# A change to a kernel

A Trainium2 kernel in raw Bass. Each change is traced through the code before it is run; then its result is given, and at the end why.

## The inputs

The reference program's inputs, by name, type and shape:

~~~text
x: float32 [16, 512, 640]
ctx_2048: float32 [16, 512, 1024]
L0_xattn_to_q_w: float32 [640, 640]
L0_xattn_to_k_w: float32 [1024, 640]
L0_xattn_to_v_w: float32 [1024, 640]
L0_xattn_to_k_object_w: float32 [1024, 640]
L0_xattn_to_v_object_w: float32 [1024, 640]
L0_xattn_to_k_others_w: float32 [1024, 640]
L0_xattn_to_v_others_w: float32 [1024, 640]
L0_xattn_to_k_ip_w: float32 [1024, 640]
L0_xattn_to_v_ip_w: float32 [1024, 640]
L0_xattn_to_out_w: float32 [640, 640]
L0_xattn_to_out_b: float32 [640]
~~~

## The kernel

This version passes the check below. Parts that the changes do not touch are left out, as marked.

~~~python
import math
from collections import namedtuple
from contextlib import ExitStack
import concourse.bass as bass
from concourse import mybir
ALU = mybir.AluOpType
ACT = mybir.ActivationFunctionType
AX_X = mybir.AxisListType.X
F32 = mybir.dt.float32
F32R = mybir.dt.float32r
BATCH = 16
TOK = 512
CH = 640
CTX = 1024
HD = 32
P = 128
QC = CH // P
CC = CTX // P
HPU = P // HD
N_TXT, N_OBJ, N_OTH = 77, 4, 4
SMALL = N_TXT + N_OBJ + N_OTH
REST = P - SMALL
GROUPS = 4
SCALE = float(HD) ** -0.5
HI, LO = 0, 1
PASSES = ((HI, HI), (HI, LO), (LO, HI))
IPN = TOK - SMALL + 1
REST_B = 8
RUN_LIST = ([("txt", 0), ("txt", 1), ("txt", 2), ("txt", 3), ("ip", 0), ("ip", 1), ("rest", 0), ("ip", 2), ("ip", 3),
             ("rest", 1)] + [("ip", b) for b in range(4, BATCH)])
RUNS = len(RUN_LIST)
TXT_BATCHES = ((0, 5), (5, 10), (10, 13), (13, 16))
TXT_ROWS = ((0, 384), (384, 768), (768, 1024), (1024, 1232))
LAST_TXT = 3
S_AFTER = {1: 0, 2: 1, 4: 2, 5: 3}
S_COLS = CH // 2
N_SM = BATCH * N_OBJ
SM = N_OBJ + N_OTH
KR = 5
K_COLS = SM + IPN
def v_tiles(n):
    return [(a, min(P, n - a)) for a in range(0, n, P)]
UNITS = BATCH * QC
QKR = 4
VR = 3
OR = 2
HR = 9
PR = 6
STEPS = 8
QT = TOK // P
KT = TOK // P
PAIRS = HPU * QT // 2
ITEMS = HPU * KT
DUOS = ITEMS // 2
ROWS_S = 3 * HD
TURN = 2 * GROUPS * HPU
ROWS_ST = ROWS_S + 2 * GROUPS
BLOCKS = ((HI, HI), (LO, HI), (HI, LO))
IP = GROUPS - 1
PARTS = ((0, HPU // 2), (HPU // 2, HPU))
PAIRS_UPTO = [2 * to for _, to in PARTS]
PRODUCTS = QC * len(PASSES)
Q_AHEAD = {5: (4, 8), 7: (11, 13)}
Q_BEHIND = {4: (0, 4), 5: (8, 11), 7: (13, 15)}
X_STEPS = {0: (0,), 1: (1,), 2: (2,), 3: (3,), 4: (4,)}
X_EARLY = 3
Y_LAG = 9
Y_AHEAD = {1: (0, 5), 3: (10, 15)}
Y_BEHIND = {1: (5, 10)}
FIRST = 4
LAST = UNITS - QC
LATE = UNITS - 2
Y_LATE = {k: (2 * k, min(2 * k + 2, PRODUCTS)) for k in range(STEPS)}
Attention = namedtuple("Attention", "sync_ops pool_ops pe_ops act_ops dve_ops wq wq_raw xs x_raw s_ps st_ps om_ps "
                                    "from_run_before from_values_weights from_values")
SyncOps = namedtuple("SyncOps", "load_rows pack_queries first_keys first_values rest")
PoolOps = namedtuple("PoolOps", "less_max rest")
PeOps = namedtuple("PeOps", "queries scores rest")
ActOps = namedtuple("ActOps", "rows rest")
DveOps = namedtuple("DveOps", "set_rows keep_queries rows rest")
def attention(nc, d):
    def sem(name):
        return nc.alloc_semaphore(name)
    def at(name, shape, dt, offset):
        return nc.alloc_sbuf_tensor_at(name, shape, dt, offset=offset)
    def size(shape):
        return 4 * math.prod(shape[1:])
    def below(name, shape, dt):
        nonlocal top
        top -= size(shape)
        return at(name, shape, dt, top)
    def above(name, shape, dt):
        nonlocal low
        low += size(shape)
        return at(name, shape, dt, low - size(shape))
# ... lines 96 to 124 left out
    s_ps = nc.alloc_psum_tensor("s_ps", [P, 2, 2, 512], F32)
    st_ps = nc.alloc_psum_tensor("st_ps", [P, 2, 512], F32)
    om_ps = nc.alloc_psum_tensor("om_ps", [P, 2, 512], F32)
# ... lines 128 to 134 left out
    rows_in, rows_set = sem("rows_in"), sem("rows_set")
# ... lines 136 to 143 left out
    sm_sub = sem("sm_sub")
# ... lines 145 to 160 left out
    def unit(u):
        return 0 <= u < UNITS
    def use(u, ring):
        return u // ring + 1
    def pair_at(m, k):
        return (m - 1, k - 6) if k >= 6 else (m - 2, k + 2)
    def duo_at(m, k):
        return (m - 3, k - 6) if k >= 6 else (m - 4, k + 2)
    def transposed(u, duo):
        return s_ps[:, 0, :, :] if u >= LATE and duo % 2 else st_ps[:, :, :]
    def product_bank(w):
        return m_ps if w in (LAST - 1, UNITS - 1) or w < LAST else s_ps[:, 1 - (w - LAST) // 2, (w - LAST) % 2, :]
    def output_rows(w):
        return out[:, w % OR, :] if w < LAST else x_raw[:, w - LAST, :]
    def small_groups(h):
        s = small[:, QT * PARTS[h][0]:QT * PARTS[h][1], :]
        return s[:, :, 0:N_TXT], s[:, :, N_TXT:SMALL].rearrange("p w (g n) -> p w g n", g=2)
    def small_stats(tile, u, h):
        s = tile[:, u % VR, :, PARTS[h][0]:PARTS[h][1], :].rearrange("p g j t -> p (j t) g")
        return s[:, :, 0], s[:, :, 1:IP]
    def over_keys(stats, n):
        dims = len(stats.shape)
        return stats.unsqueeze(dims).to_broadcast([*stats.shape, n])
    small_rows = small[ROWS_S:ROWS_ST, :, :].rearrange("p w n -> p (w n)")[:, 0:TOK]
    def sync_ops(sp):
        def block_rows(u):
            return u // QC, slice(u % QC * P, (u % QC + 1) * P)
        def load_x(m, chunks):
            for c in chunks:
                if c < QC - 1:
                    sp.wait_ge(x_read, (m // QC - 1) * (QC - 1) + c + 1)
                else:
                    sp.wait_ge(q_acc, m)
                sp.dma_start(x_raw[:, c, :], d["xT"][m // QC, c * P:(c + 1) * P, :]).then_inc(x_in[c], 16)
        def pack_keys(u):
            r, (b, cols) = u % QKR, block_rows(u)
            if u >= QKR:
                sp.wait_ge(st_done, DUOS * (u - QKR + 1))
            for n, (_, part) in enumerate(BLOCKS):
                sp.dma_start(kpack[r][n * HD:(n + 1) * HD, :, :].bitcast(F32),
                             d["kT"][b, part, cols, :].rearrange("(j c) t -> c j t", c=HD)).then_inc(k_packed[r], 16)
        def pack_queries(u):
            r = u % QKR
            if u >= QKR:
                sp.wait_ge(st_done, DUOS * (u - QKR + 1))
            sp.wait_ge(q_lo, u + 1)
            for n, (part, _) in enumerate(BLOCKS):
                sp.dma_start(qpack[r][n * HD:(n + 1) * HD, :, :].bitcast(F32), q_out[:, part, :].bitcast(F32)).then_inc(q_packed[r], 16)
        def pack_lse(u):
            sp.wait_ge(lse_turned, u + 1)
            for b in range(QT):
                rows = qpack[u % QKR][ROWS_S:ROWS_ST, :, :].bitcast(F32).rearrange("c j (t b i) -> c j t b i", t=QT, b=QT)
                sp.dma_start(rows[:, :, :, b, :], lse_t[b * TURN:(b + 1) * TURN, :].bitcast(F32)
                             .rearrange("c (t i) -> c t i", t=QT)).then_inc(lse_packed[u % QKR], 16)
        def load_values(u):
            r, (b, cols) = u % VR, block_rows(u)
            if u >= VR:
                sp.wait_ge(pv_done, KT * (u - VR + 1))
            row = 0
            for g, n in (("txt", N_TXT), ("obj", N_OBJ), ("oth", N_OTH), ("rest", REST)):
                sp.dma_start(vt[r][row:row + n, 0, :], d[f"v_{g}_rows"][b * n:(b + 1) * n, cols]).then_inc(v_in[r], 16)
                row += n
            sp.dma_start(vt[r][:, 1:KT, :], d["v_ip_rows"][b, :, cols].rearrange("(t p) n -> p t n", p=P))\
                .then_inc(v_in[r], 16)
        def load_residual(w):
            b, rows = block_rows(w)
            if w >= OR:
                sp.wait_ge(y_out[w % OR], 16 * (use(w, OR) - 1))
            sp.dma_start(out[:, w % OR, :], d["xT"][b, rows, :]).then_inc(res_in[w % OR], 16)
        def store_output(w):
            b, rows = block_rows(w)
            sp.wait_ge(y_added, w + 1)
            sp.dma_start(d["yT"][b, rows, :], output_rows(w)).then_inc(y_out[w % OR] if w < LAST else y_last, 16)
        def load_last_residuals():
            sp.wait_ge(q_acc, UNITS)
            for w in range(LAST, UNITS):
                b, rows = block_rows(w)
                sp.dma_start(output_rows(w), d["xT"][b, rows, :]).then_inc(res_last[w - LAST], 16)
        def first_keys():
            pack_keys(0)
            pack_keys(1)
            pack_queries(2)
            pack_keys(2)
        def first_values():
            load_values(0)
            load_values(1)
            pack_lse(0)
        def load_rows():
            sp.dma_start(small_rows, d["group_rows"]).then_inc(rows_in, 16)
# ... lines 250 to 268 left out
        def rest():
            pack_queries(FIRST - 1)
            pack_keys(FIRST - 1)
            for m in range(FIRST, UNITS + Y_LAG):
                slot(m)
                if m == FIRST:
                    sp.dma_start(bias[:, :], d["bias"]).then_inc(const_in, 16)
                    for c in range(QC):
                        sp.dma_start(wo_raw[:, c, :], d["wo"][c * P:(c + 1) * P, :]).then_inc(wo_in[c], 16)
            for r in range(OR):
                sp.wait_ge(y_out[r], 16 * len(range(r, LAST, OR)))
            sp.wait_ge(y_last, 16 * QC)
        return SyncOps(load_rows, pack_queries, first_keys, first_values, rest)
    def pool_ops(pool):
        def split_wo(c):
            pool.wait_ge(wo_in[c], 16)
            nc.gpsimd.tensor_copy(wo[:, HI, c, :], wo_raw[:, c, :]).then_inc(w_hi, 1)
            pool.wait_ge(w_hi, c + 1)
            nc.gpsimd.tensor_tensor(wo[:, LO, c, :], wo_raw[:, c, :], wo[:, HI, c, :].bitcast(F32),
                                    ALU.subtract).then_inc(w_lo, 1)
        def split_x(m, c):
            pool.wait_ge(x_in[c], 16 * (m // QC))
            nc.gpsimd.tensor_copy(xs[:, HI, c, :], x_raw[:, c, :]).then_inc(x_hi, 1)
            pool.wait_ge(x_hi, m - QC + c + 1)
            nc.gpsimd.tensor_tensor(xs[:, LO, c, :], x_raw[:, c, :], xs[:, HI, c, :].bitcast(F32),
                                    ALU.subtract).then_inc(x_lo, 1)
        def less_max(u, h):
            txt, two = small_groups(h)
            m_txt, m_two = small_stats(negmax, u, h)
            pool.wait_ge(row_max, 4 * u + 2 * (h + 1))
            nc.gpsimd.tensor_tensor(txt, txt, over_keys(m_txt, N_TXT), ALU.add).then_inc(sm_sub, 1)
            nc.gpsimd.tensor_tensor(two, two, over_keys(m_two, N_OBJ), ALU.add).then_inc(sm_sub, 1)
        def slot(m):
            for k in range(STEPS):
                if k in (3, 6) and unit(m - 2):
                    less_max(m - 2, k // 6)
                if m % QC == 0 and unit(m):
                    for c in X_STEPS.get(k, ()):
                        split_x(m, c)
                if m == FIRST + 2 and k < QC:
                    split_wo(k)
        def rest():
            nc.gpsimd.tensor_copy(kpack[FIRST - 1][ROWS_S:ROWS_ST, :, :],
                                  kpack[0][ROWS_S:ROWS_ST, :, :].bitcast(F32)).then_inc(rows_set, 1)
            pool.wait_ge(rows_set, QKR)
            for m in range(FIRST, UNITS + Y_LAG):
                slot(m)
        return PoolOps(less_max, rest)
    def pe_ops(pe):
        def scores(u, p):
            j, t0, n, r = p // 2, 2 * (p % 2), PAIRS * u + p, u % QKR
            if p == 0:
                pe.wait_ge(q_packed[r], 16 * len(BLOCKS) * use(u, QKR))
                pe.wait_ge(k_packed[r], 16 * len(BLOCKS) * use(u, QKR))
            if n >= 2:
                pe.wait_ge(s_exp, n - 1)
            for z in range(2):
                t = t0 + z
                last = nc.tensor.matmul(s_ps[:, n % 2, z, :], qpack[r][0:ROWS_S, j, t * P:(t + 1) * P],
                                        kpack[r][0:ROWS_S, j, :], start=True, stop=True)
            last.then_inc(s_done, 1)
        def scores_t(u, duo):
            r, n = u % QKR, DUOS * u + duo
            if duo == 0:
                pe.wait_ge(lse_packed[r], 16 * QT * use(u, QKR))
                if u == FIRST - 1:
                    pe.wait_ge(rows_set, QKR)
            if u >= LATE and duo > 0:
# ... lines 337 to 341 left out
            for z in range(2):
                kt, j = (2 * duo + z) // HPU, (2 * duo + z) % HPU
                last = nc.tensor.matmul(transposed(u, duo)[:, z, :], kpack[r][0:ROWS_ST, j, kt * P:(kt + 1) * P],
                                        qpack[r][0:ROWS_ST, j, :], start=True, stop=True)
            last.then_inc(st_done, 1)
# ... lines 347 to 357 left out
        def queries(u, products):
            if products[0] == 0:
                if unit(u - Y_LAG):
                    pe.wait_ge(y_added, u - Y_LAG + 1)
                elif u > 0:
                    pe.wait_ge(q_lo, u)
            cols = slice(u % QC * P, (u % QC + 1) * P)
            for n in products:
                c, (pw, px) = n // len(PASSES), PASSES[n % len(PASSES)]
                if u > 0 and u % QC == 0 and n % len(PASSES) == 0:
                    pe.wait_ge(x_lo, u - QC + c + 1)
                last = nc.tensor.matmul(m_ps[:, :], wq[:, pw, c, cols], xs[:, px, c, :], start=(n == 0),
                                        stop=(n == PRODUCTS - 1))
                if u % QC == QC - 1 and n % len(PASSES) == len(PASSES) - 1 and c < QC - 1:
                    last.then_inc(x_read, 1)
            if products[-1] == PRODUCTS - 1:
                last.then_inc(q_acc, 1)
# ... lines 375 to 390 left out
        def output_upto_last(w):
            pe.wait_ge(o_lo, UNITS - 1)
            if w in (LAST + 2, LAST + 3):
                pe.wait_ge(p_done, DUOS * UNITS)
            if w == UNITS - 1:
                pe.wait_ge(y_added, LAST)
            for n in range(PRODUCTS - len(PASSES)):
                z, (pw, po) = n // len(PASSES), PASSES[n % len(PASSES)]
                nc.tensor.matmul(product_bank(w), wo[:, pw, z, (w - LAST) * P:(w - LAST + 1) * P],
                                 heads[:, (LAST + z) % HR, po, :], start=(n == 0), stop=False)
        def output_last(w):
            pe.wait_ge(o_lo, UNITS)
            for n, (pw, po) in enumerate(PASSES):
                last = nc.tensor.matmul(product_bank(w), wo[:, pw, QC - 1, (w - LAST) * P:(w - LAST + 1) * P],
                                        heads[:, (UNITS - 1) % HR, po, :], start=False, stop=(n == len(PASSES) - 1))
            last.then_inc(y_done, 1)
        def products_at(m, k, q_at, y_at):
            if k in q_at and unit(m):
                queries(m, range(*q_at[k]))
            if k in y_at and unit(m - Y_LAG):
                output(m - Y_LAG, range(*y_at[k]))
# ... lines 412 to 438 left out
        def rest():
            scores_t(0, 0)
            scores_t(0, 1)
            scores(FIRST - 2, 2)
            for m in range(FIRST, LATE + 4):
                slot(m)
            for m in range(LATE + 4, UNITS + 4):
                late_slot(m)
            for w in range(LAST + 1, UNITS):
                output_upto_last(w)
            for w in range(LAST, UNITS):
                output_last(w)
        return PeOps(queries, scores, rest)
    def act_ops(act):
        def prob(u, duo):
            x = 2 * duo
            act.wait_ge(st_done, DUOS * u + duo + 1)
            kt_done = KT * u + (x + 1 - PR) // HPU + 1
            if kt_done > 0:
                act.wait_ge(pv_done, kt_done)
            at = (ITEMS * u + x) % PR
            nc.scalar.activation(probs[:, at:at + 2, :], transposed(u, duo), ACT.Exp).then_inc(p_done, 1)
        def ip_sums(u, p):
            j, t0, n, r = p // 2, 2 * (p % 2), PAIRS * u + p, u % VR
            act.wait_ge(s_max, 2 * (n + 1))
            for z in range(2):
                t = t0 + z
                last = nc.scalar.activation(s_ps[:, n % 2, z, SMALL:TOK], s_ps[:, n % 2, z, SMALL:TOK], ACT.Exp,
                                            bias=negmax[:, r, IP, j, t:t + 1],
                                            accum_out=sums[:, r, IP, j, t:t + 1])
            last.then_inc(s_exp, 1)
        def small_exp(u, h):
            act.wait_ge(sm_sub, 4 * u + 2 * (h + 1))
            part = small[:, QT * PARTS[h][0]:QT * PARTS[h][1], :]
            nc.scalar.activation(part, part, ACT.Exp).then_inc(sm_exp, 1)
        def logs_of(u):
            act.wait_ge(sm_sum, 4 * u + 4)
            act.wait_ge(s_exp, PAIRS * (u + 1))
            if u > 0:
                act.wait_ge(lse_step, 3 * u)
            nc.scalar.activation(logs[:, :, :, :], sums[:, u % VR, :, :, :], ACT.Ln).then_inc(ln_done, 1)
        def slot(m):
            for k in range(STEPS):
                u, duo = duo_at(m, k)
                if unit(u):
                    prob(u, duo)
                rows(m, k)
        def rows(m, k):
            if k == 1 and unit(m - 3):
                logs_of(m - 3)
            u, p = pair_at(m, k)
            if unit(u):
                ip_sums(u, p)
            if k == 0 and unit(m - 3):
                small_exp(m - 3, 1)
            if k == 3 and unit(m - 2):
                small_exp(m - 2, 0)
        def rest():
            prob(0, 0)
            prob(0, 1)
            for m in range(FIRST, UNITS + Y_LAG):
                slot(m)
        return ActOps(rows, rest)
    def dve_ops(dve):
        def set_rows():
            dve.wait_ge(rows_in, 16)
            for r in range(QKR - 1):
                nc.vector.tensor_copy(kpack[r][ROWS_S:ROWS_ST, :, :],
                                      small_rows.unsqueeze(1).to_broadcast([2 * GROUPS, HPU, TOK])).then_inc(rows_set, 1)
        def pair_max(u, p):
            j, t0, n, r = p // 2, 2 * (p % 2), PAIRS * u + p, u % VR
            dve.wait_ge(s_done, n + 1)
            nc.vector.tensor_reduce(negmax[:, r, IP, j, t0:t0 + 2], s_ps[:, n % 2, :, SMALL:TOK], AX_X, ALU.max,
                                    negate=True).then_inc(s_max, 1)
            for h, (first, _) in enumerate(PARTS):
                if p == 2 * first and u > 0:
                    dve.wait_ge(sm_sum, 4 * (u - 1) + 2 + 2 * h)
            if n == 0:
                dve.wait_ge(rows_set, QKR - 1)
            w = j * QT + t0
            nc.vector.tensor_copy(small[:, w:w + 2, :], s_ps[:, n % 2, :, 0:SMALL]).then_inc(s_max, 1)
        def small_max(u, h):
            txt, two = small_groups(h)
            m_txt, m_two = small_stats(negmax, u, h)
            dve.wait_ge(s_max, 2 * PAIRS * u + 2 * PAIRS_UPTO[h])
            nc.vector.tensor_reduce(m_txt, txt, AX_X, ALU.max, negate=True).then_inc(row_max, 1)
            nc.vector.tensor_reduce(m_two, two, AX_X, ALU.max, negate=True).then_inc(row_max, 1)
        def small_sums(u, h):
            txt, two = small_groups(h)
            s_txt, s_two = small_stats(sums, u, h)
            dve.wait_ge(sm_exp, 2 * u + h + 1)
            nc.vector.tensor_reduce(s_txt, txt, AX_X, ALU.add).then_inc(sm_sum, 1)
            nc.vector.tensor_reduce(s_two, two, AX_X, ALU.add).then_inc(sm_sum, 1)
        def neg_lse(u):
            hi, lo = (neglse2[:, :, part, :, :].rearrange("p t g j -> p g j t") for part in (HI, LO))
            dve.wait_ge(ln_done, u + 1)
            nc.vector.tensor_tensor(neglse[:, :, :, :], negmax[:, u % VR, :, :, :], logs[:, :, :, :],
                                    ALU.subtract).then_inc(lse_step, 1)
            dve.wait_ge(lse_step, 3 * u + 1)
            nc.vector.tensor_copy(hi, neglse[:, :, :, :]).then_inc(lse_step, 1)
            dve.wait_ge(lse_step, 3 * u + 2)
            nc.vector.tensor_tensor(lo, neglse[:, :, :, :], hi.bitcast(F32), ALU.subtract).then_inc(lse_step, 1)
        def turn_lse(u):
            dve.wait_ge(lse_step, 3 * u + 3)
            if u > 0:
                dve.wait_ge(lse_packed[(u - 1) % QKR], 16 * QT * use(u - 1, QKR))
            nc.vector.transpose(lse_t[:, :].bitcast(F32).rearrange("c (t i) -> c t i", t=QT), neglse2[:, :, :, :, :].bitcast(F32).rearrange("p t a g j -> p t (a g j)")).then_inc(lse_turned, 1)
        def keep_queries(u):
            dve.wait_ge(q_acc, u + 1)
            if u > 0:
                dve.wait_ge(q_packed[(u - 1) % QKR], 16 * len(BLOCKS) * use(u - 1, QKR))
            nc.vector.tensor_scalar(q_out[:, HI, :], m_ps[:, :], SCALE, None, ALU.mult).then_inc(q_hi, 1)
            dve.wait_ge(q_hi, u + 1)
            nc.vector.scalar_tensor_tensor(out=q_out[:, LO, :], in0=m_ps[:, :], scalar=SCALE,
                                           in1=q_out[:, HI, :].bitcast(F32), op0=ALU.mult,
                                           op1=ALU.subtract).then_inc(q_lo, 1)
        def heads_hi(u):
            dve.wait_ge(pv_done, KT * (u + 1))
            if u >= HR:
                dve.wait_ge(y_done, (u - HR) // QC * QC + QC)
            nc.vector.tensor_copy(heads[:, u % HR, HI, :], o_ps[:, :]).then_inc(o_hi, 1)
        def heads_lo(u):
            dve.wait_ge(o_hi, u + 1)
            nc.vector.tensor_tensor(heads[:, u % HR, LO, :], o_ps[:, :], heads[:, u % HR, HI, :].bitcast(F32),
                                    ALU.subtract).then_inc(o_lo, 1)
        def add_output(w):
            if w == 0:
                dve.wait_ge(const_in, 16)
            dve.wait_ge(y_done, w + 1)
            if w < LAST:
                dve.wait_ge(res_in[w % OR], 16 * use(w, OR))
            else:
                dve.wait_ge(res_last[w - LAST], 16)
            nc.vector.scalar_tensor_tensor(out=output_rows(w), in0=product_bank(w),
                                           scalar=bias[:, w % QC:w % QC + 1], in1=output_rows(w),
                                           op0=ALU.add, op1=ALU.add).then_inc(y_added, 1)
        def slot(m):
            for k in range(STEPS):
                if k == 0 and unit(m - 5):
                    heads_hi(m - 5)
                    heads_lo(m - 5)
                row_work(m, k)
                if k == (3 if m < LATE + 4 else STEPS - 1) and unit(m - Y_LAG):
                    add_output(m - Y_LAG)
                if k == 4 and unit(m - 2):
                    small_sums(m - 2, 0)
        def row_work(m, k):
            u, p = pair_at(m, k)
            if unit(u):
                pair_max(u, p)
            if k == 0 and unit(m - 1) and m > FIRST:
                keep_queries(m - 1)
            if k == 1 and unit(m - 3):
# ... lines 592 to 597 left out
        def rows(m, k):
            row_work(m, k)
            if k == 4 and unit(m - 2):
                small_sums(m - 2, 0)
        def rest():
            keep_queries(FIRST - 1)
            for m in range(FIRST, UNITS + Y_LAG):
                slot(m)
        return DveOps(set_rows, keep_queries, rows, rest)
    return Attention(sync_ops, pool_ops, pe_ops, act_ops, dve_ops, wq, wq_raw, xs, x_raw, s_ps, st_ps, om_ps,
                     from_run_before, from_values_weights, from_values)
def project_context(nc, d):
    att = d["attention"] = attention(nc, d)
    wq, wq_raw, xs, x_raw = att.wq, att.wq_raw, att.xs, att.x_raw
    v_ps, k_ps, t_ps = att.s_ps, att.st_ps, att.om_ps
    with ExitStack() as ctx:
        def sb(name, shape, dt):
            return ctx.enter_context(nc.sbuf_tensor(name, shape, dt))
        def sem(name):
            return ctx.enter_context(nc.semaphore(name))
        def landing_sb(name, shape):
            base = -(-nc.sbuf_base // 32) * 32
            return sb(name, shape, F32R), nc.alloc_sbuf_tensor_at(f"{name}_raw", shape, F32, offset=base)
        def top_sb(name, shape, dt, room):
            return nc.alloc_sbuf_tensor_at(name, shape, dt, offset=nc.sbuf_usable_end // P * P - room)
        w_bytes, small_bytes, rows_bytes, eye_bytes = 2 * CC * CH * 4, CC * 2 * N_SM * 4, CH * 4, P * 4
        late = small_bytes + rows_bytes + eye_bytes
        w1 = top_sb("w_split1", [P, 2, CC, CH], F32R, late + w_bytes)
        w1_raw = top_sb("w_split1_raw", [P, 2, CC, CH], F32, late + w_bytes)
        c_small = top_sb("c_small", [P, CC, 2 * N_SM], F32, late)
        w2, w2_raw = landing_sb("w_split2", [P, 2, CC, CH])
        c1, c1_raw = landing_sb("ctx_split1", [P, 2, CC, IPN])
        k_out = sb("k_out", [P, KR, 2, K_COLS], F32R)
        k_small = sb("k_small", [P, 2, QC, 2 * N_SM], F32R)
        from_values_out = nc.sbuf_base
        v_out = sb("v_out", [P, 2, CH], F32)
        from_w0 = nc.sbuf_base
        w0, w0_raw = landing_sb("w_split0", [P, 2, CC, CH])
        from_c0 = nc.sbuf_base
        c0, c0_raw = landing_sb("ctx_split0", [P, 2, CC, IPN])
        assert from_values_out <= att.from_values and from_w0 <= att.from_values_weights and from_c0 <= att.from_run_before
        assert nc.sbuf_base <= nc.sbuf_usable_end // P * P - late - w_bytes
        w, w_raw = (w0, w1, w2), (w0_raw, w1_raw, w2_raw)
# ... lines 641 to 649 left out
        piece_hi, piece_lo = sem("piece_hi"), sem("piece_lo")
        k_acc, k_hi, k_lo, k_fill = sem("k_acc"), sem("k_hi"), sem("k_lo"), sem("k_fill")
        v_acc, v_sb = sem("v_acc"), sem("v_sb")
        s_acc, s_sb = sem("s_acc"), sem("s_sb")
        t_done, ks_hi, ks_lo = sem("t_done"), sem("ks_hi"), sem("ks_lo")
        k_stored = [sem(f"k_stored{r}") for r in range(KR)]
        v_stored = [sem(f"v_stored{r}") for r in range(2)]
        sv_stored = sem("sv_stored")
        W = {"k_txt": (0, 16), "v_ip": (0, 32), "v_txt": (1, 16), "v_sm0": (1, 48), "v_sm1": (1, 80),
             "k_sm0": (2, 32), "k_sm1": (2, 64), "k_ip": (2, 80)}
        def group_of(run):
            return RUN_LIST[run][0]
        def txt_tokens(run):
            (b0, b1), (v0, v1) = TXT_BATCHES[run], TXT_ROWS[run]
            first, last = min(b0 * N_TXT, v0), max(b1 * N_TXT, v1)
            return first - first % 2, last + last % 2
        def width(run):
            if group_of(run) == "txt":
                first, last = txt_tokens(run)
                return last - first
            return REST_B * REST if group_of(run) == "rest" else IPN
        def k_from(run):
            if group_of(run) == "ip":
                return 1
            return TXT_BATCHES[run][0] * N_TXT - txt_tokens(run)[0]
        def k_width(run):
            if group_of(run) == "ip":
                return IPN
            n = (TXT_BATCHES[run][1] - TXT_BATCHES[run][0]) * N_TXT
            return n + k_from(run) % 2 + (n + k_from(run)) % 2
        def k_blocks(run):
            return 0 if group_of(run) == "rest" else QC
        def tiles(run):
            if group_of(run) == "ip":
                return [(P * (t + 1) - SMALL + 1, P) for t in range(TOK // P - 1)]
            if group_of(run) == "txt":
                v0, v1 = TXT_ROWS[run]
                return [(a + v0 - txt_tokens(run)[0], n) for a, n in v_tiles(v1 - v0)]
            return v_tiles(width(run))
        k_base, v_base = [0], [0]
# ... lines 690 to 692 left out
        ORDER = []
# ... lines 694 to 703 left out
        SPLITS = {}
        def spread(kind, which, first, counts):
            at, n = ORDER.index(first), 0
            for i, count in enumerate(counts):
                SPLITS.setdefault(ORDER[at + i], []).extend((kind, which, n + z) for z in range(count))
                n += count
# ... lines 710 to 718 left out
        spread("c", 6, ("k", 5, 0), (2, 2, 2, 2))
        for run in range(7, RUNS):
            if group_of(run - 1) == "rest":
                spread("c", run, ("v", run - 1, 0), (2, 3, 3))
            else:
                spread("c", run, ("k", run - 1, 1), (2, 2, 2, 2))
        for n in range(QC):
            SPLITS.setdefault(("k", RUNS - 2, n), []).extend((("q", 0, n), ("x", 0, n)))
        NUMBER = {piece: n for n, piece in enumerate(piece for step in ORDER for piece in SPLITS.get(step, ()))}
        def split_upto(*lots):
            return 1 + max(NUMBER[(kind, which, CC - 1)] for kind, which in lots)
        FIRST_S = {(1, 5): 0, (1, 7): 1}
        FIRST_Q = (2, 3, 4)
        FIRST_S.update({(m, 2 * z + 1): 4 * m - 3 + z for m in (2, 3, 4) for z in range(4)})
        FIRST_LAST = 17
        FIRST_EXP = {("k", RUNS - 1, 1): (0, 7), ("k", RUNS - 1, 2): (7, 11), ("k", RUNS - 1, 3): (11, 15),
                     ("k", RUNS - 1, 4): (15, 18)}
        FIRST_MAX = {("k", RUNS - 1, 0): (0, 1), ("k", RUNS - 1, 1): (1, 8), ("k", RUNS - 1, 2): (8, 12),
                     ("k", RUNS - 1, 3): (12, 16), ("k", RUNS - 1, 4): (16, 18)}
        FIRST_LESS = {1: (0, 0), 2: (0, 1), 3: (1, 0), 4: (1, 1)}
        def first_step(n):
            return (n + PAIRS + STEPS - 2) // STEPS, (n + PAIRS + STEPS - 2) % STEPS
        def weight_of(part, run):
            g = group_of(run)
            return f"{part}_{'ip' if g == 'rest' else g}"
        def k_place(run, m):
            if run == 0 and m >= 2:
                return (t_ps[:, 0, :], t_ps[:, 1, :], v_ps[:, 1, 0, :])[m - 2]
            return k_ps[:, (k_base[run] + m) % 2, :]
        def k_cols(run):
            if group_of(run) == "ip":
                return SM, 1, IPN - 1
            return 0, k_from(run) % 2, (TXT_BATCHES[run][1] - TXT_BATCHES[run][0]) * N_TXT
        block = ctx.enter_context(nc.Block())
        @block.sync
        def _(sp):
            def load_c(run, n):
                g, at = RUN_LIST[run]
                rows = slice(n * P, (n + 1) * P)
                if g == "ip":
                    src = d["ctxT"][at, rows, TOK - IPN:TOK]
                elif g == "txt":
                    src = d["ctxT_txt"][rows, slice(*txt_tokens(run))]
                else:
                    src = d[f"ctxT_{g}"][rows, at * width(run):(at + 1) * width(run)]
                if run >= 2 and n == 0:
                    sp.wait_ge(v_acc, v_base[run - 1])
                sp.dma_start(c_raw[run % 2][:, LO, n, 0:width(run)], src).then_inc(c_in[run % 2][n], 16)
            def load_w(name, n):
                sp.dma_start(w_raw[W[name][0]][:, LO, n, :], d[name][n * P:(n + 1) * P, :]).then_inc(w_in[W[name][0]][n], 16)
            def load_halves(part, h, n):
                slot, cols = W[f"{part}_sm{h}"][0], slice(h * S_COLS, (h + 1) * S_COLS)
                for z, g in enumerate(("obj", "oth")):
                    sp.dma_start(w_raw[slot][:, LO, n, z * S_COLS:(z + 1) * S_COLS],
                                 d[f"{part}_{g}"][n * P:(n + 1) * P, cols]).then_inc(w_in[slot][n], 16)
# ... lines 774 to 796 left out
            for n in range(CC):
                load_w("k_ip", n)
            sp.wait_ge(k_acc, k_base[LAST_TXT + 1])
            for n in range(CC):
                load_w("v_ip", n)
# ... lines 802 to 808 left out
            for n in range(CC):
                load_halves("v", 1, n)
            for run in range(7, RUNS - 1):
                for n in range(CC):
                    load_c(run, n)
            sp.wait_ge(t_done, 1)
            sp.wait_ge(s_acc, 4)
            sp.wait_ge(sv_stored, 32)
            for n in range(QC):
                sp.dma_start(wq_raw[:, n, :], d["wq"][n * P:(n + 1) * P, :]).then_inc(wq_in[n], 16)
                sp.dma_start(x_raw[:, n, :], d["xT"][0, n * P:(n + 1) * P, :]).then_inc(x_in[n], 16)
            for n in range(CC):
                load_c(RUNS - 1, n)
            first = att.sync_ops(sp)
            sp.wait_ge(v_acc, v_base[RUNS - 1])
            first.load_rows()
            for u in (0, 1):
                first.pack_queries(u)
            sp.wait_ge(v_acc, v_base[RUNS])
            for r in range(KR):
                sp.wait_ge(k_stored[r], 32 * len(range(r, k_base[RUN_LIST.index(("ip", 0)) + 1], KR)))
            first.first_keys()
            for r in range(2):
                sp.wait_ge(v_stored[r], 16 * len(range(r, v_base[RUNS], 2)))
            first.first_values()
        @block.scalar
        def _(act):
            def split_hi(kind, which, n):
                if kind == "q":
                    act.wait_ge(wq_in[n], 16)
                    nc.scalar.activation(wq[:, HI, n, :], wq_raw[:, n, :], ACT.Copy).then_inc(piece_hi, 1)
                elif kind == "x":
                    act.wait_ge(x_in[n], 16)
                    nc.scalar.activation(xs[:, HI, n, :], x_raw[:, n, :], ACT.Copy).then_inc(piece_hi, 1)
                elif kind == "w":
                    slot, landed = W[which]
                    act.wait_ge(w_in[slot][n], landed)
                    nc.scalar.activation(w[slot][:, HI, n, :], w_raw[slot][:, LO, n, :], ACT.Copy).then_inc(piece_hi, 1)
                else:
                    b, wd = which % 2, width(which)
                    act.wait_ge(c_in[b][n], 16 * (which // 2 + 1))
                    nc.scalar.activation(c[b][:, HI, n, 0:wd], c_raw[b][:, LO, n, 0:wd], ACT.Copy).then_inc(piece_hi, 1)
            def keep_k(run, m):
                k0, (to, at, n) = k_base[run] + m, k_cols(run)
                act.wait_ge(k_acc, k0 + 1)
                if k0 >= KR:
                    act.wait_ge(k_stored[k0 % KR], 32 * (k0 // KR))
                nc.scalar.activation(k_out[:, k0 % KR, HI, to:to + n], k_place(run, m)[:, at:at + n], ACT.Copy).then_inc(k_hi, 1)
            def store_k(run, m):
                k0, (g, at), rows = k_base[run] + m, RUN_LIST[run], slice(m * P, (m + 1) * P)
                act.wait_ge(k_lo, k0 + 1)
                if g == "ip":
                    act.wait_ge(k_fill, k0 - k_base[LAST_TXT + 1] + 1)
                for part in (HI, LO):
                    if g == "ip":
                        dst = d["kT"][at, part, rows, N_TXT:TOK]
                        src = k_out[:, k0 % KR, part, 0:SM + IPN - 1]
                    else:
                        dst = d["kT"][slice(*TXT_BATCHES[run]), part, rows, 0:N_TXT].rearrange("b p t -> p b t")
                        src = k_out[:, k0 % KR, part, 0:k_cols(run)[2]].rearrange("p (b t) -> p b t", t=N_TXT)
                    nc.scalar.dma_start(dst, src.bitcast(F32)).then_inc(k_stored[k0 % KR], 16)
            def keep_v(run, t):
                v0, rows = v_base[run] + t, tiles(run)[t][1]
                act.wait_ge(v_acc, v0 + 1)
                if v0 >= 2:
                    act.wait_ge(v_stored[v0 % 2], 16 * (v0 // 2))
                nc.scalar.activation(v_out[0:rows, v0 % 2, :].rearrange("p (a n) -> p a n", a=2),
                                     v_ps[0:rows, v0 % 2, :, 0:CH // 2], ACT.Copy).then_inc(v_sb, 1)
            def store_v(run, t):
                v0, (g, at), (a, rows) = v_base[run] + t, RUN_LIST[run], tiles(run)[t]
                if g == "ip":
                    dst = d["v_ip_rows"][at, t * P:(t + 1) * P, :]
                else:
                    a += txt_tokens(run)[0] if g == "txt" else at * width(run)
                    dst = d[f"v_{g}_rows"][a:a + rows, :]
                act.wait_ge(v_sb, v0 + 1)
                nc.scalar.dma_start(dst, v_out[0:rows, v0 % 2, :]).then_inc(v_stored[v0 % 2], 16)
            def keep_s(n):
                act.wait_ge(s_acc, n + 1)
                if n == 2:
                    act.wait_ge(t_done, 1)
                nc.scalar.activation(s_rows[:, n % 2 * S_COLS:(n % 2 + 1) * S_COLS], t_ps[:, n % 2, 0:S_COLS],
                                     ACT.Copy).then_inc(s_sb, 1)
            def store_s(n):
                if n == 3:
                    act.wait_ge(s_sb, 4)
                    for z, g in enumerate(("obj", "oth")):
                        nc.scalar.dma_start(d[f"v_{g}_rows"], s_rows[z * N_SM:(z + 1) * N_SM, :]).then_inc(sv_stored, 16)
            def keep_t():
                act.wait_ge(t_done, 1)
                nc.scalar.activation(k_small[:, HI, 0:4, :].rearrange("p m t -> p (m t)"), t_ps[:, 0, :], ACT.Copy).then_inc(ks_hi, 1)
                nc.scalar.activation(k_small[:, HI, 4, :], t_ps[:, 1, 0:P], ACT.Copy).then_inc(ks_hi, 1)
            def keep(step):
                kind, a, b = step
                if kind == "k":
                    keep_k(a, b)
                elif kind == "v":
                    keep_v(a, b)
                elif kind == "s":
                    keep_s(a)
                else:
                    keep_t()
            def store(step):
                kind, a, b = step
                if kind == "k":
                    store_k(a, b)
                elif kind == "v":
                    store_v(a, b)
                elif kind == "s":
                    store_s(a)
            nc.scalar.preload_act_table_set("natural_log_exp_and_others")
            first = att.act_ops(act)
            for i, step in enumerate(ORDER):
                for piece in SPLITS.get(step, ()):
                    split_hi(*piece)
                keep(step)
                if i > 0:
                    store(ORDER[i - 1])
                if step in FIRST_EXP:
                    for n in range(*FIRST_EXP[step]):
                        first.rows(*first_step(n))
            store(ORDER[-1])
            for r in range(KR):
                act.wait_ge(k_stored[r], 32 * len(range(r, k_base[RUNS], KR)))
            for r in range(2):
                act.wait_ge(v_stored[r], 16 * len(range(r, v_base[RUNS], 2)))
            act.wait_ge(sv_stored, 32)
        @block.vector
        def _(dve):
            def split_lo(kind, which, n):
                dve.wait_ge(piece_hi, NUMBER[(kind, which, n)] + 1)
                if kind == "q":
                    hi, lo, raw = wq[:, HI, n, :], wq[:, LO, n, :], wq_raw[:, n, :]
                elif kind == "x":
                    hi, lo, raw = xs[:, HI, n, :], xs[:, LO, n, :], x_raw[:, n, :]
                elif kind == "w":
                    slot = W[which][0]
                    hi, lo, raw = w[slot][:, HI, n, :], w[slot][:, LO, n, :], w_raw[slot][:, LO, n, :]
                else:
                    b, wd = which % 2, width(which)
                    hi, lo, raw = c[b][:, HI, n, 0:wd], c[b][:, LO, n, 0:wd], c_raw[b][:, LO, n, 0:wd]
                nc.vector.tensor_tensor(lo, raw, hi.bitcast(F32), ALU.subtract).then_inc(piece_lo, 1)
            def keep_k(run, m):
                k0, (to, at, n) = k_base[run] + m, k_cols(run)
                dve.wait_ge(k_hi, k0 + 1)
                nc.vector.tensor_tensor(k_out[:, k0 % KR, LO, to:to + n], k_place(run, m)[:, at:at + n],
                                        k_out[:, k0 % KR, HI, to:to + n].bitcast(F32), ALU.subtract).then_inc(k_lo, 1)
            def keep_t():
                dve.wait_ge(ks_hi, 2)
                nc.vector.tensor_tensor(k_small[:, LO, 0:4, :].rearrange("p m t -> p (m t)"), t_ps[:, 0, :],
                                        k_small[:, HI, 0:4, :].rearrange("p m t -> p (m t)").bitcast(F32),
                                        ALU.subtract).then_inc(ks_lo, 1)
                nc.vector.tensor_tensor(k_small[:, LO, 4, :], t_ps[:, 1, 0:P], k_small[:, HI, 4, :].bitcast(F32),
                                        ALU.subtract).then_inc(ks_lo, 1)
            first = att.dve_ops(dve)
            for step in ORDER:
                for piece in SPLITS.get(step, ()):
                    split_lo(*piece)
                if step == ("k", RUNS - 1, 0):
                    for u in range(2):
                        first.keep_queries(u)
                    dve.wait_ge(v_acc, v_base[RUNS])
                    first.set_rows()
                if step[0] == "k":
                    keep_k(step[1], step[2])
                elif step[0] == "t":
                    keep_t()
                if step in FIRST_MAX:
                    for n in range(*FIRST_MAX[step]):
                        first.rows(*first_step(n))
                        if n == FIRST_Q[-1]:
                            first.keep_queries(2)
        @block.gpsimd
        def _(pool):
            def fill_small(run, m):
                k0, b = k_base[run] + m, RUN_LIST[run][1]
                pool.wait_ge(k_hi, k0 + 1)
                src = k_small[:, :, m, :].rearrange("p a (g t) -> p a g t", g=2)[:, :, :, b * N_OBJ:(b + 1) * N_OBJ]
                nc.gpsimd.tensor_copy(k_out[:, k0 % KR, :, 0:SM].rearrange("p a (g t) -> p a g t", g=2), src).then_inc(k_fill, 1)
            pool.wait_ge(ks_lo, 2)
            first = att.pool_ops(pool)
            for kind, run, m in ORDER:
                if kind == "k" and group_of(run) == "ip":
                    fill_small(run, m)
                    if run == RUNS - 1:
                        if m in FIRST_LESS:
                            first.less_max(*FIRST_LESS[m])
        @block.tensor
        def _(pe):
            def k_first():
                for q in range(CC):
                    pe.wait_ge(piece_lo, NUMBER[("c", 0, q)] + 1)
                    for m in range(QC):
                        for z, (pw, px) in enumerate(PASSES):
                            last = nc.tensor.matmul(k_place(0, m)[:, 0:k_width(0)], w[0][:, pw, q, m * P:(m + 1) * P],
                                                    c[0][:, px, q, 0:k_width(0)], start=(q == 0 and z == 0),
                                                    stop=(q == CC - 1 and z == len(PASSES) - 1))
                        if q == CC - 1:
                            last.then_inc(k_acc, 1)
            first = att.pe_ops(pe)
            def first_scores(n):
                if n == 0:
                    pe.wait_ge(v_sb, v_base[RUNS])
                first.scores(n // PAIRS, n % PAIRS)
            def k_block(run, m):
                k0, n, name = k_base[run] + m, k_width(run), weight_of("k", run)
                a = 0 if group_of(run) == "ip" else k_from(run) - k_from(run) % 2
                if m == 0:
                    pe.wait_ge(piece_lo, split_upto(("c", run), ("w", name)))
                pe.wait_ge(k_lo, k0 - 1 if k0 >= QC + 2 else 2)
                for q in range(CC):
                    for z, (pw, px) in enumerate(PASSES):
                        last = nc.tensor.matmul(k_place(run, m)[:, 0:n], w[W[name][0]][:, pw, q, m * P:(m + 1) * P],
                                                c[run % 2][:, px, q, a:a + n], start=(q == 0 and z == 0),
                                                stop=(q == CC - 1 and z == len(PASSES) - 1))
                    if q == CC - 1:
                        last.then_inc(k_acc, 1)
                    if run == RUNS - 1 and (m, q) in FIRST_S:
                        first_scores(FIRST_S[(m, q)])
            def v_tile(run, t):
                v0, (a, rows), name = v_base[run] + t, tiles(run)[t], weight_of("v", run)
                if t == 0:
                    pe.wait_ge(piece_lo, split_upto(("c", run), ("w", name)))
                if v0 == 1:
                    pe.wait_ge(k_lo, QC)
                if v0 >= 2:
                    pe.wait_ge(v_sb, v0 - 1)
                for half in range(2):
                    for q in range(CC):
                        for z, (px, pw) in enumerate(PASSES):
                            last = nc.tensor.matmul(v_ps[0:rows, v0 % 2, half, 0:CH // 2], c[run % 2][:, px, q, a:a + rows],
                                                    w[W[name][0]][:, pw, q, half * (CH // 2):(half + 1) * (CH // 2)],
                                                    start=(q == 0 and z == 0), stop=(q == CC - 1 and z == len(PASSES) - 1))
                last.then_inc(v_acc, 1)
            def small(n):
                slot, landed = W[("k_sm0", "k_sm1", "v_sm0", "v_sm1")[n]]
                pe.wait_ge(cs_in, 32)
                if n < 2:
                    pe.wait_ge(k_lo, QC)
                else:
                    pe.wait_ge(ks_lo, 2)
                for q in range(CC):
                    pe.wait_ge(w_in[slot][q], landed)
                    for g in range(2):
                        last = nc.tensor.matmul(t_ps[g * N_SM:(g + 1) * N_SM, n % 2, 0:S_COLS],
                                                c_small[:, q, g * N_SM:(g + 1) * N_SM],
                                                w_raw[slot][:, LO, q, g * S_COLS:(g + 1) * S_COLS],
                                                start=(q == 0), stop=(q == CC - 1))
                last.then_inc(s_acc, 1)
            def small_transposes():
                pe.wait_ge(eye_in, 16)
                pe.wait_ge(s_sb, 2)
                for m in range(QC):
                    last = nc.tensor.transpose(t_ps[:, m // 4, m % 4 * P:(m % 4 + 1) * P], s_rows[:, m * P:(m + 1) * P], eye[:, :])
                last.then_inc(t_done, 1)
            for kind, a, b in ORDER:
# ... lines 1065 to 1067 left out
                elif kind == "k":
                    if (a, b) == (RUNS - 1, 2):
                        for z, n in enumerate(FIRST_Q):
                            first.queries(2, range(z * PRODUCTS // len(FIRST_Q), (z + 1) * PRODUCTS // len(FIRST_Q)))
                            first_scores(n)
                    k_block(a, b)
                elif kind == "v":
                    if a == RUNS - 1:
                        if b == 0:
                            pe.wait_ge(piece_lo, 1 + max(NUMBER[("q", 0, QC - 1)], NUMBER[("x", 0, QC - 1)]))
                            pe.wait_ge(s_sb, 4)
                        if b < 2:
                            first.queries(b, range(PRODUCTS))
                    v_tile(a, b)
                elif kind == "s":
                    small(a)
                else:
                    small_transposes()
            first_scores(FIRST_LAST)
            first.queries(FIRST - 1, range(PRODUCTS))
def attend(nc, d):
    att = d["attention"]
    with ExitStack() as ctx:
        block = ctx.enter_context(nc.Block())
        @block.sync
        def _(sp):
            att.sync_ops(sp).rest()
        @block.gpsimd
        def _(pool):
            att.pool_ops(pool).rest()
        @block.tensor
        def _(pe):
            att.pe_ops(pe).rest()
        @block.scalar
        def _(act):
            att.act_ops(act).rest()
        @block.vector
        def _(dve):
            att.dve_ops(dve).rest()
WEIGHTS = {"k_txt": "to_k_w", "v_txt": "to_v_w", "k_obj": "to_k_object_w", "v_obj": "to_v_object_w",
           "k_oth": "to_k_others_w", "v_oth": "to_v_others_w", "k_ip": "to_k_ip_w", "v_ip": "to_v_ip_w",
           "wq": "to_q_w", "wo": "to_out_w"}
def build(nc, d):
    project_context(nc, d)
    attend(nc, d)
def kernel(**inputs):
    import numpy as _np
    import concourse.bacc as _bacc
    from concourse import mybir as _mybir
    from concourse.bass_utils import run_bass_kernel_spmd as _run
    x, context = _np.asarray(inputs["x"]), _np.asarray(inputs["ctx_2048"])
    host = {"xT": x.transpose(0, 2, 1), "ctxT": context.transpose(0, 2, 1)}
    by_channel = context.transpose(2, 0, 1)
    at = 0
    for g, n in (("txt", N_TXT), ("obj", N_OBJ), ("oth", N_OTH), ("rest", REST)):
        host[f"ctxT_{g}"] = by_channel[:, :, at:at + n].reshape(CTX, BATCH * n)
        at += n
# ... lines 1125 to 1136 left out
    for name, a in host.items():
        arrays[f"in_{name}"] = _np.ascontiguousarray(a)
        d[name] = nc.dram_tensor(f"in_{name}", a.shape, F32, kind="ExternalInput").ap()
    d["kT"] = nc.dram_tensor("kT", (BATCH, 2, CH, TOK), F32, kind="Internal").ap()
    for g, n in (("txt", N_TXT), ("obj", N_OBJ), ("oth", N_OTH), ("rest", REST)):
        d[f"v_{g}_rows"] = nc.dram_tensor(f"v_{g}_rows", (BATCH * n, CH), F32, kind="Internal").ap()
    d["v_ip_rows"] = nc.dram_tensor("v_ip_rows", (BATCH, TOK - P, CH), F32, kind="Internal").ap()
    d["yT"] = nc.dram_tensor("out_yT", (BATCH, CH, TOK), F32, kind="ExternalOutput").ap()
# ... lines 1145 to 1148 left out
~~~

## The check

Each version is built for the chip and then run in the instruction-level simulator with its race detector on. The run must end, and the outputs must be finite and agree with the reference within bounds. A version can fail by a data race, a semaphore race, a deadlock, NaN or inf, wrong values, a read of memory that it has not written, or a refusal by the build. The simulator fills memory that was never written with NaN and refuses most reads of bytes that still belong to an earlier tile.

## Change 1, to the kernel above

~~~diff
--- before.py
+++ after.py
@@ -73,6 +73,7 @@
 Y_LATE = {k: (2 * k, min(2 * k + 2, PRODUCTS)) for k in range(STEPS)}
 Attention = namedtuple("Attention", "sync_ops pool_ops pe_ops act_ops dve_ops wq wq_raw xs x_raw s_ps st_ps om_ps "
                                     "from_run_before from_values_weights from_values")
+Projections = namedtuple("Projections", "sync scalar vector gpsimd tensor")
 SyncOps = namedtuple("SyncOps", "load_rows pack_queries first_keys first_values rest")
 PoolOps = namedtuple("PoolOps", "less_max rest")
 PeOps = namedtuple("PeOps", "queries scores rest")
@@ -308,6 +309,7 @@
                 if m == FIRST + 2 and k < QC:
                     split_wo(k)
         def rest():
+            pool.wait_ge(sm_sub, 4 * (FIRST - 2))
             nc.gpsimd.tensor_copy(kpack[FIRST - 1][ROWS_S:ROWS_ST, :, :],
                                   kpack[0][ROWS_S:ROWS_ST, :, :].bitcast(F32)).then_inc(rows_set, 1)
             pool.wait_ge(rows_set, QKR)
@@ -614,7 +616,7 @@
         def sb(name, shape, dt):
             return ctx.enter_context(nc.sbuf_tensor(name, shape, dt))
         def sem(name):
-            return ctx.enter_context(nc.semaphore(name))
+            return nc.alloc_semaphore(name)
         def landing_sb(name, shape):
             base = -(-nc.sbuf_base // 32) * 32
             return sb(name, shape, F32R), nc.alloc_sbuf_tensor_at(f"{name}_raw", shape, F32, offset=base)
@@ -749,9 +751,7 @@
             if group_of(run) == "ip":
                 return SM, 1, IPN - 1
             return 0, k_from(run) % 2, (TXT_BATCHES[run][1] - TXT_BATCHES[run][0]) * N_TXT
-        block = ctx.enter_context(nc.Block())
-        @block.sync
-        def _(sp):
+        def sync_part(sp):
             def load_c(run, n):
                 g, at = RUN_LIST[run]
                 rows = slice(n * P, (n + 1) * P)
@@ -831,8 +831,9 @@
             for r in range(2):
                 sp.wait_ge(v_stored[r], 16 * len(range(r, v_base[RUNS], 2)))
             first.first_values()
-        @block.scalar
-        def _(act):
+            for r in range(KR):
+                sp.wait_ge(k_stored[r], 32 * len(range(r, k_base[RUNS], KR)))
+        def scalar_part(act):
             def split_hi(kind, which, n):
                 if kind == "q":
                     act.wait_ge(wq_in[n], 16)
@@ -928,13 +929,7 @@
                     for n in range(*FIRST_EXP[step]):
                         first.rows(*first_step(n))
             store(ORDER[-1])
-            for r in range(KR):
-                act.wait_ge(k_stored[r], 32 * len(range(r, k_base[RUNS], KR)))
-            for r in range(2):
-                act.wait_ge(v_stored[r], 16 * len(range(r, v_base[RUNS], 2)))
-            act.wait_ge(sv_stored, 32)
-        @block.vector
-        def _(dve):
+        def vector_part(dve):
             def split_lo(kind, which, n):
                 dve.wait_ge(piece_hi, NUMBER[(kind, which, n)] + 1)
                 if kind == "q":
@@ -978,8 +973,7 @@
                         first.rows(*first_step(n))
                         if n == FIRST_Q[-1]:
                             first.keep_queries(2)
-        @block.gpsimd
-        def _(pool):
+        def gpsimd_part(pool):
             def fill_small(run, m):
                 k0, b = k_base[run] + m, RUN_LIST[run][1]
                 pool.wait_ge(k_hi, k0 + 1)
@@ -993,8 +987,8 @@
                     if run == RUNS - 1:
                         if m in FIRST_LESS:
                             first.less_max(*FIRST_LESS[m])
-        @block.tensor
-        def _(pe):
+            pool.wait_ge(k_acc, k_base[RUNS])
+        def tensor_part(pe):
             def k_first():
                 for q in range(CC):
                     pe.wait_ge(piece_lo, NUMBER[("c", 0, q)] + 1)
@@ -1085,24 +1079,31 @@
                     small_transposes()
             first_scores(FIRST_LAST)
             first.queries(FIRST - 1, range(PRODUCTS))
+            pe.wait_ge(k_lo, k_base[RUNS])
+        d["projections"] = Projections(sync_part, scalar_part, vector_part, gpsimd_part, tensor_part)
 def attend(nc, d):
-    att = d["attention"]
+    projections, att = d["projections"], d["attention"]
     with ExitStack() as ctx:
         block = ctx.enter_context(nc.Block())
         @block.sync
         def _(sp):
+            projections.sync(sp)
             att.sync_ops(sp).rest()
         @block.gpsimd
         def _(pool):
+            projections.gpsimd(pool)
             att.pool_ops(pool).rest()
         @block.tensor
         def _(pe):
+            projections.tensor(pe)
             att.pe_ops(pe).rest()
         @block.scalar
         def _(act):
+            projections.scalar(act)
             att.act_ops(act).rest()
         @block.vector
         def _(dve):
+            projections.vector(dve)
             att.dve_ops(dve).rest()
 WEIGHTS = {"k_txt": "to_k_w", "v_txt": "to_v_w", "k_obj": "to_k_object_w", "v_obj": "to_v_object_w",
            "k_oth": "to_k_others_w", "v_oth": "to_v_others_w", "k_ip": "to_k_ip_w", "v_ip": "to_v_ip_w",
~~~

### Trace

1. The diff, hunk by hunk.
- A `Projections` tuple is added.
- Pool `rest()` gains `pool.wait_ge(sm_sub, 4 * (FIRST - 2))` before the copy into `kpack[3]` rows 96 to 103.
- The projection `sem` becomes `nc.alloc_semaphore`.
- The five block bodies of `project_context` become functions, so the first Block and its end go.
- SP gains a final wait on all `k_stored`.
- ACT loses its final waits on `k_stored`, `v_stored` and `sv_stored`.
- Pool gains `k_acc >= k_base[RUNS]`, and PE gains `k_lo >= k_base[RUNS]`.
- `attend` emits each engine's projection part, then its `rest()`, in one Block.

2. Names and lifetimes. `d["projections"]` is set at the end of `project_context`, and `build` calls `attend` afterwards. The SBUF context tensors leave their ExitStack before their instructions are emitted. `attend` allocates nothing, and the attention tensors already have offsets, so no later printed allocation takes those addresses. The semaphores no longer leave a context, so no number is returned while the emitted code uses it. Both families were already alive together before. `w_in` needs 24, `c_in` 16 and the attention rings a few dozen, which is below the 256 on the core, of which some are reserved.

3. Does the new SP wait hang? `RUNS` is 10 + 12 = 22. SP reaches the wait after `pack_lse(0)`, which needs `lse_turned >= 1`. `logs_of(0)` is emitted at m=3, k=1, which is `first_step(11)` = (25//8, 25%8) = (3, 1), inside ACT's projection part. The last printed `first_step(17)` is (3, 7). ACT's last `store_k` needs `k_lo` and `k_fill`, and neither waits on a later SP transfer. The scores inside run 21 stop at n = 17, unit 2, packed by `first_keys`, which comes earlier on SP. No cycle appears; the end of DVE's `row_work` is left out.

4. Can Pool meet `sm_sub >= 8`? `FIRST_LESS` gives four `less_max` calls of two increments each, which is exactly 8. They need `row_max` up to 4*1 + 4 = 8 from DVE's rows. `k_acc` comes from PE alone and reaches `k_base[RUNS]` at its last block. Both are reachable. Only Pool increments `sm_sub`, so no other increment can meet the wait.

5. Does Pool's copy read a written `kpack[0]`? DVE's `set_rows()` increments `rows_set` three times. `pair_max(0, 0)` then has `dve.wait_ge(rows_set, QKR - 1)` before the copy whose `s_max` leads to `row_max`. Pool's `less_max` waits on `row_max`, so the rows were complete. The copy gives the fourth increment, and `rows_set >= 4` follows. On GPSIMD the Trainium skill (GPSIMD Engine Reference) says consecutive instructions are not a barrier between cores. The new `sm_sub` wait covers the earlier `less_max` completions, and the last `fill_small(21, 4)` precedes `less_max(1, 1)` in that queue.

6. What of PSUM at the join? `k_ps` is `st_ps`. PE's first attention matmuls are `scores_t(0, 0)` and `scores_t(0, 1)` into `st_ps`. The last readers of those banks are ACT `keep_k`, incrementing `k_hi`, and DVE `keep_k`, incrementing `k_lo`. DVE waits `k_hi` before each, and `k_lo` is on the instruction that reads the bank. The new `pe.wait_ge(k_lo, k_base[RUNS])` therefore orders both readers of every key block. `scores(2, 2)` is n = 18 and waits `s_exp >= 17`, the exponent of n = 16 in the same slot. `v_ps` was drained before `first_scores(0)` through `v_sb`. PSUM closes.

7. DRAM. `first_keys` reads batch 0 only, since u < 5, after the `k_stored` counts through ("ip", 0). `pack_keys(3)` and later ones, up to batch 15, follow the new SP wait. Value loads follow the full `v_stored` wait, and `sv_stored >= 32` was waited before the `wq` loads. ACT's removed waits are thus replaced for DRAM readers, which all sit on SP.

8. SBUF reuse. From the bottom stand `w2` at 2*8*640*4 = 40960 bytes, `c1` at 27392, `k_out` at 17440 and `k_small` at 5120, so `from_values_out` is about 90912 bytes above the bottom. The asserts protect what lies above. Below it lie buffers first written in `attend`; their offsets are in the omitted lines. The writers are taken in turn.
- SP (`qpack[3]`, `kpack[3]`, weights, residuals): after all `k_stored`. Each store waited on `k_lo`, and the ip stores on `k_fill` too, so PE reads, DVE reads and DMA reads are all finished.
- DVE `heads_hi(0)` at m=5: before it, DVE ran m=4, k=6, `pair_at` = (3, 0). Unit 3's scores need `q_packed[3]`, which SP sends after its `k_stored` wait. Ordered.
- Pool `split_x` at m=5 and `split_wo` at m=6: `wo_in` comes from SP's `rest()`, and `split_x` writes `xs`, already used. Ordered.

9. ACT `prob(0, 0)` writes `probs[:, 0:2, :]`. It waits `st_done >= 1`. PE gave this after all key blocks and after `k_lo`, so `w2`, `c1` and DVE's `k_out` reads are safe; ACT itself waited `k_fill` for `k_small`. Are the last DMA reads of `k_out` finished? `prob(0, 0)` is reached through `lse_packed[0]`, which SP issued before its last `k_stored` wait, so that wait does not cover it. All six `probs` slots are written in this window. If `probs` lay over `k_out`, the last store would be unordered. The allocation is in the lines left out, so no overlap can be shown.

10. Pool's `kpack[3]` copy has the same shape of question. `k_acc` covers PE's reads of `w2` and `c1`, and `sm_sub` covers Pool's own fills. Neither covers a DMA out of `k_out`. It is harmless if `kpack[3]` lies over `w2` or `c1`, 68352 bytes that hold it easily. Again the offset is left out.

11. Correction to step 8's breadth: DVE's `keep_queries(3)` also writes early in `rest()`, but into `q_out`, used since unit 0, and it waits `q_packed[2]`. It opens nothing. ACT's `small_exp` and `ip_sums` likewise touch buffers already used by the projection part.

12. Weighing. Every printed wait chain across the join closes: PSUM by `k_lo`, DRAM and SP writes by `k_stored`, Pool by `k_acc` and `sm_sub`. The riskiest new access is `prob(0, 0)` into `probs`. `act.wait_ge(st_done, ...)` behind PE's `k_lo` wait closes it, except against the last `k_out` stores if the hidden offsets overlap. No printed line shows that overlap, so a pass is forecast, with a data race as the remaining danger.

Verdict before the run: it passes the check (chance of passing: 66 in 100).

### Result

The version passed the check. It also gave the right result on a Trainium2 chip.

## Why change 1 passed

A near version failed with a data race:

~~~text
RaceCondition: Serialization hazard (Pool instruction with Q7 core 6 reading SBUF partitions 96-111 then Pool instruction with Q7 core 0 reading SBUF partitions 96-111): the earlier instruction is Pool instruction #93 and engine Pool is only synchronized with Pool instructions through #90 when the current instruction issues; two Q7 cores both reading, or both writing, the same 16 SBUF partitions at the same time can corrupt data and hang the Pool engine (seen on trn2 hardware). Make the Pool engine wait for the earlier instruction's completion before it issues the current one.
Earlier instruction:
[cut]
~~~

From that version to this one:

~~~diff
--- before.py
+++ after.py
@@ -310,4 +310,5 @@
                     split_wo(k)
         def rest():
+            pool.wait_ge(sm_sub, 4 * (FIRST - 2))
             nc.gpsimd.tensor_copy(kpack[FIRST - 1][ROWS_S:ROWS_ST, :, :],
                                   kpack[0][ROWS_S:ROWS_ST, :, :].bitcast(F32)).then_inc(rows_set, 1)
~~~

The tightest place is Pool's first instruction in `rest()`, the copy from `kpack[0]` to `kpack[FIRST - 1]` on rows `ROWS_S:ROWS_ST`, partitions 96 to 103. A Pool instruction counts its Q7 cores from its operand's start partition, so core 0 handles these rows. `less_max` spans all 128 partitions, and there core 6 handles 96 to 111. Queue order does not hold core 0 back while core 6 still works.

The near version lacks only `pool.wait_ge(sm_sub, 4 * (FIRST - 2))`. Its message names core 6 and then core 0 reading partitions 96-111, with #93 unfinished and Pool synchronized only through #90. The message as printed names no source lines. The pair is likely the last `less_max(1, 1)` instruction and this copy.

The wait asks for 4 * (4 - 2) = 8. Four `less_max` calls with two increments each give exactly 8, so it passes only when the last one has completed. `pool.wait_ge(k_acc, k_base[RUNS])` counts PE's work and says nothing about Pool's last `less_max`.

The same copy stood in the earlier passing kernel. There the end of the first `nc.Block()` likely separated it from `less_max`; the Block's inner workings are not printed.

The core count and the ban on two cores sharing 16 partitions come from the message; the GPSIMD page supplies that consecutive Pool instructions are no barrier.

The trace in hindsight. Step 5 decided it: it names the copy's Pool neighbours and says the `sm_sub` wait "covers the earlier `less_max` completions". It treats the matter as general queue order and misses that a start at partition 96 moves those rows from core 6 to core 0; step 12 then ranks `prob(0, 0)` as the riskiest access.

Step 3 is false in "The scores inside run 21 stop at n = 17". `FIRST_S` ends at 4*4 - 3 + 3 = 16, and `first_scores(FIRST_LAST)` issues n = 17 after the `ORDER` loop.

Steps 8, 9 and 10 rest on left-out allocations. The pass means the detector found no unordered overlap of `probs` or `kpack[3]` with `k_out`; the hidden offsets stay unprinted.

To carry over. When removing a Block boundary joins two Pool instruction streams, compare the start partitions of neighbouring Pool instructions. If they differ, the same partitions may fall to different Q7 cores, so look for a Pool wait that covers the earlier instruction's completion, or an explicit drain, even when both only read there.
